# A change to a kernel

A Trainium2 kernel in raw Bass. Each change is traced through the code before it is run; then its result is given, and at the end why.

## The inputs

The reference program's inputs, by name, type and shape:

~~~text
x: float32 [8, 256, 512]
ctx_2048: float32 [8, 256, 512]
L0_attn_qkv_w: float32 [1536, 512]
L0_attn_qkv_b: float32 [1536]
L0_attn_gate_w: float32 [512, 512]
L0_attn_gate_b: float32 [512]
L0_attn_proj_w: float32 [512, 512]
L0_attn_proj_b: float32 [512]
L0_attn_norm_w: float32 [512]
L0_xattn_Wq: float32 [1024, 512]
L0_xattn_Wk: float32 [512, 128]
L0_xattn_Wv: float32 [512, 128]
L0_xattn_Wsk: float32 [512, 128]
L0_xattn_Wsv: float32 [512, 128]
L0_xattn_Wo: float32 [512, 512]
L0_ffn_base_w: float32 [512, 512]
L0_ffn_base_b: float32 [512]
L0_ffn_router_w: float32 [8, 512]
L0_ffn_router_b: float32 [8]
L0_ffn_lora_A: float32 [8, 512, 16]
L0_ffn_lora_B: float32 [8, 16, 512]
~~~

## The kernel

This version passes the check below. Parts that the changes do not touch are left out, as marked.

~~~python
from contextlib import ExitStack
import numpy as np
import concourse.bass as bass
from concourse import mybir
F32 = mybir.dt.float32
BF16 = mybir.dt.bfloat16
ALU = mybir.AluOpType
ACT = mybir.ActivationFunctionType
AX = mybir.AxisListType
P = 128
S = 32
NB, N, C = 8, 256, 512
T = N // P
KT = C // P
HA, DA = 16, 32
HT = P // DA
TOK = P // HA
GRP = P // TOK
HB, KVB, DB = 32, 8, 16
G = HB // KVB
WIN = 64
QB = N // S
# ... lines 23 to 29 stand in the diff
def constants():
    f = {}
    f["eye"] = np.eye(P)
    f["ones"] = np.ones((P, P))
    f["ramp"] = np.broadcast_to(np.arange(E, 0, -1.0), (P, E))
    f["neghalf"] = np.full((P, 2), -0.5)
    f["halfm"] = np.tile(np.kron(np.eye(2), np.ones((DB, 1))), (4, 1))
# ... lines 37 to 39 left out
    sel = np.zeros((HT, S, HT, P))
# ... lines 41 to 48 left out
    tokhot, other = np.zeros((HT, S, P)), np.zeros((HT, S, 4, P))
# ... lines 50 to 54 left out
    b["rep"] = np.tile(np.tile(np.eye(S), (1, G)), (4, 1))
# ... lines 56 to 92 left out
    def pack(d):
        at, cols = {}, 0
        for name, a in d.items():
            at[name] = (cols, a.shape[1]); cols += a.shape[1]
        return at, np.concatenate(list(d.values()), axis=1).astype(np.float32)
    return pack(f), pack(b)
def program(nc, d, out):
    (f_at, f_arr), (b_at, b_arr) = constants()
    ctx = ExitStack()
    with ctx:
        def sb(name, shape, dt=F32):
            return ctx.enter_context(nc.sbuf_tensor(name, shape, dt))
# ... lines 105 to 115 left out
        class Chain:
# ... lines 117 to 121 left out
            def link(self, ins):
                self.k += 1
                ins.then_inc(self.s.sem, 1)
                self.eng.wait_ge(self.s.sem, self.s.per * self.b + self.k)
# ... lines 126 to 128 left out
        CB = b_at["maxp0"][0]
# ... lines 130 to 132 left out
        eye, ones, ramp, neghalf, halfm = fc("eye"), fc("ones"), fc("ramp"), fc("neghalf"), fc("halfm")
        eyeb, rep = bc("eye"), bc("rep")
        key = bc("key").rearrange("p (c n) -> p c n", c=2)
        tri = bc("tri").rearrange("p (b q) -> p b q", b=2)
        slopes = bc("slopes").rearrange("p (f n) -> p f n", f=2)
        places = bc("places").rearrange("p (c n) -> p c n", c=QB)
        side = bc("side").rearrange("p (j n) -> p j n", j=KB)
        sel = bc("sel").rearrange("p (c g) -> p c g", c=HT)
        tokhot, other = bc("tokhot"), bc("other")
        mask_nat = bc("mask_nat").rearrange("p (c n) -> p c n", c=2)
# ... lines 143 to 160 left out
        xq_t = sb("xq_t", [P, KT, N], BF16)
# ... lines 162 to 165 left out
        k8 = sb("k8", [P, T, S, HA])
        v8t = [nat[:, t, t, :].rearrange("p (j d) -> p j d", j=GRP) for t in range(T)]
        kv_bd = sb("kv_bd", [P, KT, P])
        p_a = sb("p_a", [P, HA, P])
        max_a = sb("max_a", [P, 2, HT, HT])
# ... lines 171 to 176 stand in the diff
        out_a = sb("out_a", [P, T, C])
        q8 = sb("q8", [P, T, S, HA])
        stats = sb("stats", [P, T, 6])
        mv_a = sb("mv_a", [P, T, 2])
        rs_a = sb("rs_a", [P, 5, T])
        x1 = sb("x1", [P, T, C])
        x1_t = sb("x1_t", [P, KT, N])
# ... lines 184 to 191 stand in the diff
        maxt_b = sb("maxt_b", [P, 2, QB, P], BF16)
        p_b = sb("p_b", [P, 2, 4, 4 * P])
        o_nat = sb("o_nat", [P, G * QB, S])
        rinv_b = sb("rinv_b", [P, G * QB])
        on_b = sb("on_b", [P, G * QB, S])
        o_fb = sb("o_fb", [P, G, N])
# ... lines 198 to 201 left out
        x2_t = sb("x2_t", [P, KT, N])
# ... lines 203 to 209 left out
        ps = ctx.enter_context(nc.psum_tensor("ps", [P, 8, 512], F32))
        bank = lambda k: ps[:, k, :]
        bankb = lambda k: ps[:, k, :].bitcast(BF16)
# ... lines 213 to 239 left out
        kept = Signal("kept", 0)
        pkept = Signal("pkept", 0)
# ... lines 242 to 261 left out
        m_parts = Signal("m_parts", 2)
        m_turn = Signal("m_turn", 2)
        m_here = Signal("m_here", 2)
        st_full = Signal("st_full", 8)
        pa_here = Signal("pa_here", 2)
        oa_full = Signal("oa_full", 2)
# ... lines 268 to 287 left out
        ct_here = Signal("ct_here", 2)
        k_full = Signal("k_full", 1)
        k_here = Signal("k_here", 4)
        v_full = Signal("v_full", 1)
        v_here = Signal("v_here", 1)
# ... lines 293 to 297 left out
        q_here = Signal("q_here", 2)
        sb_full = Signal("sb_full", 16)
        sb_max = Signal("sb_max", 16)
        mb_parts = Signal("mb_parts", 2)
        mb_turn = Signal("mb_turn", 2)
        mb_here = Signal("mb_here", 2)
# ... lines 304 to 332 left out
        out1 = Signal("out1", 1)
# ... lines 334 to 337 left out
        ch = {n: Chain("ch_" + n, k) for n, k in dict(a1=2, a2=6, a2o=6, a3=4, a4=3, b2=6, b3=2, b4=3, c1=15, c2=3).items()}
        block = ctx.enter_context(nc.Block())
        xv = d["x"].rearrange("b (t p) c -> b p t c", p=P)
        cv = d["ctx_2048"].rearrange("b (t p) c -> b p t c", p=P)
# ... lines 342 to 347 stand in the diff
            return (0, 2, 3)[w] if b < 2 else 0
        def run(eng, stages, early=None, late=None, mix=None):
            def step(i):
                if early and i == -1:
# ... lines 352 to 356 left out
                for lag, stage in stages:
                    if 0 <= i - lag < NB:
# ... lines 359 to 362 left out
        def _(sp):
            rows = lambda w, n, k: w[n * P:(n + k) * P, :].rearrange("(a p) c -> p a c", p=P)
# ... lines 365 to 367 left out
            for n in range(2):
                sp.dma_start(raw[n], rows(d["L0_attn_qkv_w"], 4 * n, 4)).then_inc(raw_in[n].sem, 16)
            x_load(0)
            for n in range(2):
                sp.dma_start(raw_v[n], rows(d["L0_attn_qkv_w"], 8 + 2 * n, 2)).then_inc(v_in.sem, 16)
            sp.dma_start(cf[:, :], d["const_f"]).then_inc(cf_in.sem, 16)
            sp.dma_start(cb[:, P:], d["const_b"][:, P:CB]).then_inc(cb_in.sem, 16)
            sp.dma_start(qkv_bias[:, :], row(d["L0_attn_qkv_b"]).to_broadcast([P, 3 * C])).then_inc(bias_in.sem, 16)
            for n in range(2):
# ... lines 377 to 382 stand in the diff
                (maxq_b[:, :, :, :, :].rearrange("p f i r s -> p (f i r s)"), d["const_b"][:, CB + P:]),
# ... lines 384 to 395 stand in the diff
                sp.dma_start(wk_raw[:, n * KT:(n + 1) * KT, :],
                             d["L0_xattn_" + w].rearrange("(k p) n -> p k n", p=P)).then_inc(mix_in.sem, 16)
            for n, w in enumerate(("Wsv", "Wv")):
                sp.dma_start(wkv[:, 2 + n, :, :], d["L0_xattn_" + w].rearrange("(k p) n -> p k n", p=P)).then_inc(wv_in.sem, 16)
            def late():
                sp.wait_ge(signed.sem, 4)
                sp.wait_ge(summed.sem, 4)
                for n in range(2):
                    sp.dma_start(raw_base[n], rows(d["L0_ffn_base_w"], 2 * n, 2)).then_inc(base_in.sem, 16)
                sp.dma_start(router_nat, d["L0_ffn_router_w"]).then_inc(rout_in.sem, 16)
            def mix():
                loads = []
                for k in range(KVB):
                    at = (k % 4) * S + (k // 4) * DB
# ... lines 410 to 416 left out
                for dst, src in loads:
                    sp.dma_start(dst, src).then_inc(late_in.sem, 16)
# ... lines 419 to 445 left out
        def _(pool):
# ... lines 447 to 460 left out
            def a1(b):
# ... lines 462 to 464 left out
                for t in range(T):
                    ins = pool.tensor_tensor(x_res[:, t, :], x_in[:, t, :], proj_bias[:, :], ALU.add)
# ... lines 467 to 481 left out
            def b4(b):
                vb_here(pool, b)
                pool.tensor_tensor(rs_b[:, 1, :], rs_b[:, 0, :], neghalf, ALU.pow).then_inc(rb_here.sem, 1)
            def c1(b):
                x2_turn(pool, b)
                for t in range(T):
                    ins = pool.tensor_tensor(z_c[:, t, :], x2[:, t, :], base_bias[:, :], ALU.add)
# ... lines 489 to 494 left out
        def _(act):
            act.dma_start(cb[:, 0:P], d["const_b"][:, 0:P]).then_inc(eye_in.sem, 16)
# ... lines 497 to 499 left out
            def turned_keep(n):
                act.wait_ge(turned.sem, n + 1)
                act.activation(qkv_sign[:, :, n * C:(n + 1) * C].rearrange("p k (j o) -> p k j o", j=4),
                               ps[:, 2 * n:2 * n + 2, :].bitcast(BF16).rearrange("p b (k j o) -> p (b k) j o", k=2, j=4),
                               ACT.Copy).then_inc(kept.sem, 1)
# ... lines 505 to 515 left out
            def base_keep(b, part):
# ... lines 517 to 519 left out
                if part == 0:
                    act.activation(rl[:, :, 0:E], ps[:, 4, 0:KT * E].rearrange("p (k e) -> p k e", e=E), ACT.Copy).then_inc(kept.sem, 1)
                act.activation(base_t[:, 2 * part:2 * part + 2, :], ps[:, 6:8, :], ACT.Copy).then_inc(kept.sem, 1)
            def b1_mix(b):
# ... lines 524 to 534 left out
            def a1(b):
                xq_turn(act, b)
                pr_full.before(act, b)
                act.activation(xq_t[:, :, :].rearrange("p k (t n) -> p t k n", t=T),
                               bankb(0).rearrange("p (t k n) -> p t k n", t=T, k=KT), ACT.Copy).then_inc(xq_here.sem, 1)
            def a1_state(b):
                kv_full(act, b)
                for s in range(HT):
                    ins = act.activation(kv_bd[s * S:(s + 1) * S, :, s * S:(s + 1) * S],
                                          bank(0)[s * S:(s + 1) * S, :].rearrange("p (k n) -> p k n", k=KT)[:, :, s * S:(s + 1) * S], ACT.Copy)
                ins.then_inc(kv_here.sem, 1)
            def a1_q(b):
                qt_turn(act, b)
                act.activation(q_t[:, :, :], bank(1).rearrange("p (k n) -> p k n", k=KT), ACT.Copy).then_inc(qt_here.sem, 1)
            def a1_v(b):
                vt_turn(act, b)
                for t in range(T):
                    act.activation(v8t[t].rearrange("p (c a) d -> p a c d", a=HT),
# ... lines 553 to 564 stand in the diff
                               accum_out=st_a[:, 3, t:t + 1]).then_inc(sq_here.sem, 1)
            def a3_t(b):
                oq_turn(act, b)
                act.activation(xq_t[:, :, :].rearrange("p k (t n) -> p t k n", t=T),
                               bankb(0).rearrange("p (t k n) -> p t k n", t=T, k=KT), ACT.Copy).then_inc(oq_here.sem, 1)
            def norm_apply(z, rs, row, dst, t):
                return act.activation(dst[:, t, :], z[:, t, :], ACT.Identity, scale=rs[:, row + 1, t:t + 1], bias=rs[:, row + 2, t:t + 1])
            def a4(b, t):
                    sa_here(act, b)
                    x2_here.before(act, b)
                    norm_apply(out_a, rs_a, 2, x1, t).then_inc(x1_here.sem, 1)
# ... lines 576 to 583 left out
            def b1_x1(b, t):
                    x1_turn(act, b, t + 1)
                    act.activation(x1_t[:, :, t * P:(t + 1) * P], bank(6 + t).rearrange("p (k n) -> p k n", k=KT),
                                   ACT.Copy).then_inc(x1t_here.sem, 1)
            def b1_c(b, t):
                    c_turn(act, b, t + 1)
                    act.activation(c_t[:, :, t * P:(t + 1) * P], bank(6 + t).rearrange("p (k n) -> p k n", k=KT),
                                   ACT.Copy).then_inc(ct_here.sem, 1)
            def b1_kc(b):
                kc_full(act, b)
                k_here.before(act, b)
                act.activation(kc_b[:, :], bank(0)[:, 0:N], ACT.Copy).then_inc(kc_here.sem, 1)
            def b1_k(b, src):
                if src:
# ... lines 598 to 603 stand in the diff
                    act.activation(k_b[:, half, :, src, :],
                                   (kc_b[:, :], bank(6)[:, 0:N])[src].rearrange("p (c k) -> p c k", c=QB), ACT.Copy,
                                   scale=halfm[:, half:half + 1]).then_inc(k_here.sem, 1)
            def b1_v(b):
                v_full(act, b)
                act.activation(v_b[:, :, :, 0:DB], bank(7).rearrange("p (j g d) -> p j g d", j=KB, g=KVB), ACT.Copy).then_inc(v_here.sem, 1)
            def b1_qc(b, n):
                qc_full(act, b, n + 1)
                q_here.before(act, b)
                act.activation(qc_b[:, n, :], bank(0), ACT.Copy).then_inc(qc_here.sem, 1)
            def b2(b, half):
                mb_turn(act, b, half + 1)
                act.activation(maxt_b[:, half, :, :], bankb(4).rearrange("p (i n) -> p i n", i=QB), ACT.Copy).then_inc(mb_here.sem, 1)
            def b3(b, m):
# ... lines 618 to 624 left out
                act.activation(p_b[:, j % 2, :, 0:cols], ps[:, 4:8, 0:cols], ACT.Exp, scale=DB ** -0.5).then_inc(pb_here.sem, 1)
            def c1_x2(b, t):
                    x2_turn(act, b, t + 1)
                    act.activation(x2_t[:, :, t * P:(t + 1) * P], bank(1).rearrange("p (k n) -> p k n", k=KT),
                                   ACT.Copy).then_inc(x2t_here.sem, 1)
            def c1(b):
                lg_here(act, b)
                act.activation(g_c[:, 2, :, :], g_c[:, 1, :, :], ACT.Exp).then_inc(ex_here.sem, 1)
            def c2(b):
                gm_turn(act, b)
                act.activation(gm_t[:, :, :], bank(1)[:, 0:2 * P].rearrange("p (t n) -> p t n", t=T), ACT.Copy).then_inc(gmt_here.sem, 1)
# ... lines 636 to 644 stand in the diff
        def _(pe):
            pe.wait_ge(eye_in.sem, 16)
            def sign_turn(n):
                for k in range(KT):
                    for j in range(4):
                        mm = pe.transpose(bankb(2 * n + k // 2)[:, (k % 2) * C + j * P:(k % 2) * C + (j + 1) * P],
                                          sgn[n % 2][:, j, k * P:(k + 1) * P], eyeb)
# ... lines 652 to 656 left out
            pe.wait_ge(kept.sem, 1)
            def early():
# ... lines 659 to 662 left out
                pe.matmul(bank(1)[:, 0:4], ones, abs_sums[:, 0:4], start=True, stop=True).then_inc(total.sem, 1)
                pe.wait_ge(cb_in.sem, 16)
            def late():
                pe.wait_ge(signed.sem, 6)
                sign_turn(3)
# ... lines 668 to 674 stand in the diff
                if not (isinstance(b, int) and b == 0):
                    return
                if part == 0:
# ... lines 678 to 683 stand in the diff
                else:
                    pe.wait_ge(kept.sem, 5)
                for k in (2 * part, 2 * part + 1):
                    for j in range(4):
                        mm = pe.transpose(bank(6 + k % 2)[:, j * P:(j + 1) * P], raw_base[j // 2][:, j % 2, k * P:(k + 1) * P], eye)
                mm.then_inc(turned.sem, 1)
            def keep_on(b, alone, n):
                if isinstance(b, int) and b == alone:
                    for _ in range(n):
                        pe.matmul(bank(0 if alone else 5), eyeb, bc("sel"), start=True, stop=True)
# ... lines 694 to 700 left out
            def a1_qkv(b, t, which=range(3)):
                for w in which:
                    n = 3 * t + w
                    if isinstance(b, int) and b == 0:
                        pe.wait_ge(kept.sem, min(n, 2) + 1)
# ... lines 706 to 732 left out
            def a1_state(b):
# ... lines 734 to 739 left out
            def a1_v(b, t):
                if t == 0:
                    qt_here(pe, b)
                    kv_here(pe, b)
                    if not (isinstance(b, int) and b < 2):
                        ob_read(pe, b - 2)
                keep_on(b, 0, 4)
                t8_here(pe, b, 3 * t + 3)
                carried(pe, "pe")
                for j in range(GRP):
                    c, a = j // HT, j % HT
                    mm = pe.transpose(bank(a)[:, (t * 4 + c) * DA:(t * 4 + c + 1) * DA],
                                      v8[a * S:(a + 1) * S, c * TOK:(c + 1) * TOK, :].rearrange("p n h -> p (n h)"),
# ... lines 753 to 781 stand in the diff
                    for c in quarters:
# ... lines 783 to 804 stand in the diff
                        for f in range(KT):
                            mm = pe.matmul(bank(2)[:, f * P:(f + 1) * P], q_t[:, f, :], kv_bd[:, f, :], start=True, stop=True)
                        mm.then_inc(rec_full.sem, 1)
            def a3_t(b):
                keep_on(b, 0, 8)
                o_round(pe, b)
                kc_here(pe, b)
                for t in range(T):
                    for k in range(KT):
                        mm = pe.transpose(bankb(0)[:, t * C + k * P:t * C + (k + 1) * P], xq[:, t, k * P:(k + 1) * P], eyeb)
# ... lines 815 to 837 left out
            def b1_c(b, t):
                if t == 0:
                    if isinstance(b, int) and b == 0:
                        pe.wait_ge(pkept.sem, 1)
                        pe.wait_ge(kept.sem, 6)
# ... lines 843 to 848 left out
            def b1_qc(b, n, ks):
# ... lines 850 to 870 left out
            def b1_q(b, n, ks):
# ... lines 872 to 880 left out
            def b1_k(b):
# ... lines 882 to 885 left out
            def b1_v(b, js):
                if isinstance(b, int) and b == 0:
                    pe.wait_ge(wv_in.sem, 32)
                x1t_here(pe, b)
                for j in js:
                    for k in range(KT):
                        for n in range(4):
                            c, src = n // 2, n % 2
                            at = 2 * S * j + S * c
                            mm = pe.matmul(bank(7)[n * S:(n + 1) * S, j * P:(j + 1) * P], (c_t, x1_t)[src][:, k, at:at + S],
                                           wkv[:, 2 + src, k, :], start=(k == 0), stop=(k == KT - 1))
                if KB - 1 in js:
# ... lines 898 to 936 stand in the diff
                for i in range(QB):
                    mm = pe.transpose(bankb(4)[:, i * P:(i + 1) * P], maxq_b[:, half, i, :, :].rearrange("p r s -> p (r s)"), eyeb)
                mm.then_inc(mb_turn.sem, 1)
            def b3_s(b, m):
                half, j = m // KB, m % KB
                keep_on(b, NB - 1, 4)
                if m == 0:
                    mb_here(pe, b)
                    sb_max(pe, b)
# ... lines 946 to 951 left out
                for r in range(4):
                    at = slice(r * S, r * S + 10)
# ... lines 954 to 962 left out
            def b3_w(b, m):
                half, j = m // KB, m % KB
# ... lines 965 to 976 left out
            def b4(b, t, n):
# ... lines 978 to 1010 left out
            def c2(b, t, half):
# ... lines 1012 to 1019 left out
                for k in (2 * half, 2 * half + 1):
# ... lines 1021 to 1024 left out
            of = lambda f, n: lambda b: f(b, n)
            of = lambda f, *n: lambda b: f(b, *n)
            run(pe, [(C_, of(b3_s, 0)), (A, of(a1_qkv, 1, [0])), (C_, of(b3_s, 1)), (A, of(a1_qkv, 1, [1])), (C_, of(b3_w, 0)),
                     (C_, of(b3_s, 2)), (A, of(a1_qkv, 1, [2])), (C_, of(b3_w, 1)), (C_, of(b3_s, 3)), (C_, of(b3_w, 2)), (C_, of(b3_s, 4)),
# ... lines 1029 to 1038 stand in the diff
                     (A, of(a3, 0)), (C_, of(c2, 0, 0)), (B, of(b2_max, 0)), (A, of(a3, 1)), (B, of(b2, 1, 0)), (NEXT, a1),
                     (B, of(b2, 1, 1)), (C_, of(c2, 0, 1)), (C_, of(c2_lora, 0)), (B, of(b2, 1, 2)), (NEXT, of(a1_qkv, 0, [0])), (C_, of(c2, 1, 0)),
                     (B, of(b2, 1, 3)), (NEXT, of(a1_qkv, 0, [1])), (C_, of(c2, 1, 1)), (C_, of(c2_lora, 1)), (B, of(b2_max, 1)), (NEXT, of(a1_qkv, 0, [2]))], early, late)
        @block.vector
        def _(dve):
            def a0_max(b):
# ... lines 1045 to 1048 left out
                c.link(dve.tensor_scalar(st_a[:, 0, :], st_a[:, 7, :], 1e-5, None, ALU.max))
# ... lines 1050 to 1072 left out
            def late():
# ... lines 1074 to 1077 left out
                dve.tensor_copy(proj_sign[:, :, :].rearrange("p k (j o) -> p k j o", j=4),
                                ps[:, 6:8, :].bitcast(BF16).rearrange("p b (k j o) -> p (b k) j o", k=2, j=4)).then_inc(pkept.sem, 1)
            def proj_scale(b):
# ... lines 1081 to 1092 left out
            def a0_round(b):
# ... lines 1094 to 1096 left out
                dve.tensor_scalar(xq[:, :, :], y_a, MAGIC, MAGIC, ALU.add, ALU.subtract).then_inc(x_round.sem, 1)
            def a3_round(b):
# ... lines 1099 to 1101 left out
                dve.tensor_scalar(xq[:, :, :], y_a, MAGIC, MAGIC, ALU.add, ALU.subtract).then_inc(o_round.sem, 1)
            def a1_nat(b, t, which=range(3)):
                for w in which:
                    qkv_full(dve, b, 3 * t + w + 1)
                    dve.scalar_tensor_tensor(nat[:, t, w, :], bank(nat_bank(b, w)), st_a[:, 2, t:t + 1], qkv_bias[:, w * C:(w + 1) * C],
                                             ALU.mult, ALU.add).then_inc(nat_here.sem, 1)
            def a1_t8(b, t, which):
                for w in which:
                    dst = (q8[:, t, :, :], k8[:, t, :, :], v8[:, :, :])[w]
# ... lines 1111 to 1113 left out
                    dve.transpose(dst.rearrange("p n h -> p h n"), nat[:, t, w, :].rearrange("p (h d) -> p h d", d=DA)).then_inc(t8_here.sem, 1)
            def a2_max(b, t):
                    c = ch["a2"]
                    if t == 0:
# ... lines 1118 to 1133 stand in the diff
                    c = ch["a2o"]; c.start(dve, b, 3 * t + 2 * part)
                    if part == 0:
                        if t == 0:
# ... lines 1137 to 1144 stand in the diff
                    ins = dve.tensor_tensor(out_a[:, t, :].rearrange("p (h d) -> p h d", d=DA),
                                            out_a[:, t, :].rearrange("p (h d) -> p h d", d=DA),
                                            rinv_a[:, :].unsqueeze(2).to_broadcast([P, HA, DA]), ALU.mult)
                    if t == 0:
                        ins.then_inc(outa_here.sem, 1)
                    else:
                        ins.then_inc(out1.sem, 1)
                        c.end()
            def a2_rec(b):
                    out1(dve, b)
                    rec_full(dve, b)
                    dve.tensor_tensor(out_a[:, 1, :], bank(2), out_a[:, 1, :], ALU.add).then_inc(outa_here.sem, 1)
            def a3_ms(b):
                sq_here(dve, b)
                dve.tensor_scalar(rs_a[:, 0, :], st_a[:, 3, :], 1.0 / C, EPS_RMS, ALU.mult, ALU.add).then_inc(ms_here.sem, 1)
            def a3(b, part):
                c = ch["a3"]; c.start(dve, b, part)
                if part == 0:
                    rms_here(dve, b)
                    for t in range(T):
                        ins = dve.scalar_tensor_tensor(out_a[:, t, :], out_a[:, t, :], rs_a[:, 1, t:t + 1], norm_w[:, :], ALU.mult, ALU.mult)
# ... lines 1166 to 1173 left out
            def a3_z(b, t):
                    x_kept(dve, b)
                    pr_full(dve, b, t + 1)
                    dve.scalar_tensor_tensor(out_a[:, t, :], bank(0), st_a[:, 6, t:t + 1], x_res[:, t, :], ALU.mult, ALU.add).then_inc(za_here.sem, 1)
# ... lines 1178 to 1187 left out
            def norm_shift(b, mv, rs, row, rstd, done):
                rstd(dve, b)
                dve.scalar_tensor_tensor(rs[:, row + 2, :], mv[:, :, 0], -1.0, rs[:, row + 1, :], ALU.mult, ALU.mult).then_inc(done.sem, 1)
# ... lines 1191 to 1199 left out
            def b1_q(b, n):
# ... lines 1201 to 1203 left out
                dve.tensor_tensor(q_b[:, :, 2 * n:2 * n + 2, :].rearrange("p i h q -> p h i q"), cols(bank(4 + n)), cols(qc_b[:, n, :]),
                                  ALU.add).then_inc(q_here.sem, 1)
            def b2(b, half, pair, n):
# ... lines 1207 to 1213 left out
                    ins.then_inc(sb_max.sem, 1)
            def b2_max(b, half):
# ... lines 1216 to 1224 left out
                dve.tensor_tensor(part[2], m1, part[1], ALU.subtract).then_inc(mb_parts.sem, 1)
                if half:
                    c.end()
            half = G * QB // 2
# ... lines 1229 to 1235 left out
            def b3_on(b, r):
# ... lines 1237 to 1241 left out
                dve.tensor_tensor(on_b[:, :, r * DB:(r + 1) * DB], o_nat[:, :, 0:DB],
                                  rinv_b[:, :].unsqueeze(2).to_broadcast([P, G * QB, DB]), ALU.mult).then_inc(on_here.sem, 1)
                if r:
                    c.end()
            def b3_of(b, n):
                        on_here(dve, b)
                        dve.transpose(o_fb[:, 2 * n:2 * n + 2, :].rearrange("p h (i q) -> p (h i) q", q=S),
                                      on_b[:, n * half:(n + 1) * half, :]).then_inc(of_here.sem, 1)
            def b4_z(b, t):
                wo_full(dve, b, t + 1)
                dve.tensor_tensor(x1[:, t, :], bank(4 + t), x1[:, t, :], ALU.add).then_inc(zb_here.sem, 1)
            def b4(b, part):
# ... lines 1254 to 1261 left out
            def c1(b):
# ... lines 1263 to 1269 left out
                dve.tensor_tensor(gr(1), gr(0), wide(0), ALU.subtract).then_inc(lg_here.sem, 1)
            def c1_top(b, part):
# ... lines 1272 to 1276 left out
                if part < 2:
                    at = (2, 5)[part]
# ... lines 1279 to 1293 left out
                dve.scalar_tensor_tensor(gr(10), gr(9), SCALING, wide(5), ALU.mult, ALU.mult).then_inc(g1.sem, 1); g1(dve, b, 3)
                gm_turn.before(dve, b)
                for t in range(T):
                    ins = dve.tensor_tensor(gm[:, t, :].rearrange("p (e r) -> p e r", e=E), pl[:, t, E:E + P].rearrange("p (e r) -> p e r", e=E),
# ... lines 1298 to 1309 left out
                if part == T:
                    c.end()
            def c2_y(b):
                norm_shift(b, mv_c, rs_c, 0, rc_here, sc_here)
# ... lines 1314 to 1322 stand in the diff
                      (B, of(b2_max, 0)), (A, of(a3_z, 0)), (NEXT, a0_round), (A, of(a4_stats, 0)), (A, of(a3_z, 1)), (B, of(b2, 1, 0, 0)),
                      (B, of(b2, 1, 0, 1)), (B, of(b2, 1, 1, 0)), (B, of(b2, 1, 1, 1)), (A, of(a4_stats, 1)), (C_, of(c2_z, 0)),
                      (B, of(b2, 1, 2, 0)), (B, of(b2, 1, 2, 1)), (NEXT, of(a1_nat, 0, (0,))), (B, of(b2, 1, 3, 0)), (B, of(b2, 1, 3, 1)),
                      (B, of(b2_max, 1)), (A, of(a4_stats, 2)), (NEXT, of(a1_nat, 0, (1,))), (C_, of(c2, 0)), (C_, of(c2_z, 1)),
                      (C_, of(c2, 1)), (NEXT, of(a1_t8, 0, (0,))), (NEXT, of(a1_nat, 0, (2,))), (C_, of(c2, 2)), (NEXT, of(a1_t8, 0, (1,))),
                      (C_, c2_y), (NEXT, of(a1_nat, 1, (0,))), (NEXT, of(a1_t8, 0, (2,))), (A, a4), (NEXT, of(a1_nat, 1, (1,))),
                      (NEXT, of(a1_nat, 1, (2,))), (B, of(b3, 0))], early, late)
# ... lines 1330 to 1347 left out
~~~

## The check

Each version is built for the chip and then run in the instruction-level simulator with its race detector on. The run must end, and the outputs must be finite and agree with the reference within bounds. A version can fail by a data race, a semaphore race, a deadlock, NaN or inf, wrong values, a read of memory that it has not written, or a refusal by the build. The simulator fills memory that was never written with NaN and refuses most reads of bytes that still belong to an earlier tile.

## Change 1, to the kernel above

~~~diff
--- before.py
+++ after.py
@@ -23,7 +23,7 @@
 KB = N // (2 * S)
 E, R = 8, 16
 SCALING = 2.0
-EARLY, LATE = 6, 1 + KVB + KT
+EARLY, LATE = 7, 1 + KVB + KT
 BIG = -1.0e30
 MAGIC = 12582912.0
 EPS_RMS, EPS_LN = 1e-6, 1e-5
@@ -171,6 +171,9 @@
         maxp_a = sb("maxp_a", [P, HT, S], BF16)
         piece = [maxp_a[:, :, p:3 * HT:3] for p in range(3)]
         maxt_a = sb("maxt_a", [P, P], BF16)
+        maxp_0 = sb("maxp_0", [P, HT, S], BF16)
+        piece_0 = [maxp_0[:, :, p:3 * HT:3] for p in range(3)]
+        maxt_0 = sb("maxt_0", [P, P], BF16)
         sum_a = sb("sum_a", [P, HA, DA])
         v8 = sum_a[:, :, :].rearrange("p a b -> p (a b)").rearrange("p (n h) -> p n h", h=HA)
         rinv_a = sb("rinv_a", [P, HA])
@@ -184,8 +187,10 @@
         c_t = sb("c_t", [P, KT, N])
         qc_b = sb("qc_b", [P, 2, 2 * N])
         kc_b = sb("kc_b", [P, N])
-        q_b = sb("q_b", [P, QB, G, S])
-        k_b = sb("k_b", [P, 2, QB, 2, S])
+        qk_b = sb("qk_b", [P, 2 * QB * G * S])
+        q_b = qk_b[:, 0:QB * G * S].rearrange("p (i g s) -> p i g s", i=QB, g=G)
+        k_b = qk_b[:, QB * G * S:].rearrange("p (f c s k) -> p f c s k", f=2, c=QB, s=2)
+        p_0 = qk_b[:, :].rearrange("p (a n) -> p a n", n=P)
         v_b = sb("v_b", [P, KB, KVB, S])
         max_b = sb("max_b", [P, 2, 2, QB, 4])
         maxq_b = sb("maxq_b", [P, 2, QB, 4, S], BF16)
@@ -342,6 +347,10 @@
         ov = out.rearrange("b (t p) c -> b p t c", p=P)
         one = lambda v, b: v[bass.ds(b, 1), :, :, :].rearrange("a p t c -> p (a t) c")
         NEXT, A, B, C_, D_ = -1, 0, 1, 2, 3
+        def apart(b, t):
+            return isinstance(b, int) and b == 0 and t == 1
+        def a_bank(b, t):
+            return 4 if apart(b, t) else 0
         def ff_bank(b, t):
             return 2 + t if isinstance(b, int) and b == NB - 1 else 1
         def nat_bank(b, w):
@@ -377,6 +386,7 @@
                 sp.dma_start(raw_proj[n], rows(d["L0_attn_proj_w"], 2 * n, 2)).then_inc(proj_in.sem, 16)
             early_loads = [
                 (maxp_a[:, :, :], d["const_b"][:, CB:CB + P].rearrange("p (a s) -> p a s", a=HT)),
+                (maxp_0[:, :, :], d["const_b"][:, CB:CB + P].rearrange("p (a s) -> p a s", a=HT)),
                 (proj_bias[:, :], row(d["L0_attn_proj_b"]).to_broadcast([P, C])),
                 (norm_w[:, :], row(d["L0_attn_norm_w"]).to_broadcast([P, C])),
                 (router_bias[:, :], row(d["L0_ffn_router_b"]).to_broadcast([P, E])),
@@ -384,12 +394,12 @@
                 (base_bias[:, :], row(d["L0_ffn_base_b"]).to_broadcast([P, C])),
             ]
             assert len(early_loads) == EARLY
-            for dst, src in early_loads[:2]:
+            for dst, src in early_loads[:3]:
                 sp.dma_start(dst, src).then_inc(w_in.sem, 16)
             sp.wait_ge(signed.sem, 2)
             sp.wait_ge(summed.sem, 2)
             sp.dma_start(wq_raw, d["L0_xattn_Wq"].rearrange("(k p) n -> p k n", p=P)).then_inc(mix_in.sem, 16)
-            for dst, src in early_loads[2:]:
+            for dst, src in early_loads[3:]:
                 sp.dma_start(dst, src).then_inc(w_in.sem, 16)
             sp.wait_ge(turned.sem, 3)
             for n, w in enumerate(("Wsk", "Wk")):
@@ -553,12 +563,13 @@
                                    ps[:, 0:4, t * P:(t + 1) * P].rearrange("p a (c d) -> p a c d", c=4), ACT.Copy).then_inc(vt_here.sem, 1)
             def a2_m(b, t):
                 m_turn(act, b, t + 1)
-                act.activation(maxt_a[:, :], bankb(3)[:, 0:P], ACT.Copy).then_inc(m_here.sem, 1)
+                act.activation((maxt_0 if apart(b, t) else maxt_a)[:, :], bankb(a_bank(b, t) + 3)[:, 0:P], ACT.Copy).then_inc(m_here.sem, 1)
             def a2_x(b, t):
-                if t == 1:
+                if t == 1 and not apart(b, t):
                     oa_full(act, b, 1)
                 st_full(act, b, 4 * t + 4)
-                act.activation(p_a[:, :, :].rearrange("p (a h) n -> p a (h n)", a=HT), ps[:, 0:HT, :], ACT.Exp, scale=DA ** -0.5).then_inc(pa_here.sem, 1)
+                dst = p_0 if apart(b, t) else p_a
+                act.activation(dst[:, :, :].rearrange("p (a h) n -> p a (h n)", a=HT), ps[:, a_bank(b, t):a_bank(b, t) + HT, :], ACT.Exp, scale=DA ** -0.5).then_inc(pa_here.sem, 1)
             def a3_sq(b, t):
                 outa_here(act, b, t + 1)
                 act.activation(nat[:, t, 0, :], out_a[:, t, :], ACT.Square,
@@ -598,6 +609,8 @@
                     k_full(act, b)
                 else:
                     kc_here(act, b)
+                    if isinstance(b, int) and b == 0:
+                        oa_full(act, 0)
                     if not (isinstance(b, int) and b == 0):
                         pb_here(act, b - 1)
                 for half in range(2):
@@ -636,9 +649,9 @@
             of = lambda f, n: lambda b: f(b, n)
             of = lambda f, *n: lambda b: f(b, *n)
             run(act, [(C_, of(b3, 2)), (C_, of(b3, 3)), (C_, of(b3, 4)), (C_, of(b3, 5)), (C_, of(b3, 6)), (C_, of(b3, 7)), (B, of(b1_k, 0)),
-                      (B, of(b1_qc, 1)), (A, a1_q), (A, a1_state), (A, a1_v), (A, of(a2_m, 0)), (A, of(a2_x, 0)), (A, of(base_keep, 0)), (A, of(base_keep, 1)), (A, b1_mix),
+                      (B, of(b1_qc, 1)), (A, a1_q), (A, a1_state), (A, a1_v), (A, of(a2_m, 0)), (A, of(a2_x, 0)), (A, b1_mix),
                       (C_, of(b4_x2, 0)), (C_, of(b4_x2, 1)), (B, of(a4, 0)), (B, of(a4, 1)), (B, of(b1_x1, 0)), (B, of(b1_x1, 1)),
-                      (A, of(a3_sq, 0)), (B, b1_v), (A, of(a2_m, 1)), (B, of(b1_k, 1)), (A, of(a2_x, 1)), (A, of(b1_c, 0)), (A, of(b1_c, 1)),
+                      (A, of(a3_sq, 0)), (B, b1_v), (A, of(a2_m, 1)), (B, of(b1_k, 1)), (A, of(a2_x, 1)), (A, of(base_keep, 0)), (A, of(base_keep, 1)), (A, of(b1_c, 0)), (A, of(b1_c, 1)),
                       (A, of(a3_sq, 1)), (C_, of(c1_x2, 0)), (C_, of(c1_x2, 1)), (C_, c1), (A, of(b1_qc, 0)), (A, b1_kc), (A, a3_t),
                       (C_, c2), (B, of(b2, 0)), (NEXT, a1), (B, of(b2, 1)), (B, of(b3, 0)), (B, of(b3, 1)), (C_, c2_y)], early, late)
         @block.tensor
@@ -668,7 +681,7 @@
             def proj_total(b):
                 if not (isinstance(b, int) and b == 0):
                     return
-                pe.wait_ge(kept.sem, 3)
+                out1(pe, 0)
                 pe.wait_ge(summed.sem, 6)
                 pe.matmul(bank(4)[:, 0:2], ones, abs_sums[:, 4:6], start=True, stop=True).then_inc(total.sem, 1)
             def base_turn(b, part):
@@ -678,6 +691,7 @@
                     pe.wait_ge(pkept.sem, 1)
                     pe.wait_ge(scaled.sem, 4)
                     pe.wait_ge(rout_in.sem, 16)
+                    out1(pe, 0)
                     for k in range(KT):
                         pe.transpose(bank(4)[:, k * E:(k + 1) * E], router_nat[0:E, k * P:(k + 1) * P], eye[0:E, 0:E])
                     pe.wait_ge(base_in.sem, 32)
@@ -753,29 +767,31 @@
                                       eye[a * S:(a + 1) * S, a * S:(a + 1) * S])
                 mm.then_inc(vt_turn.sem, 1)
             def a2_s(b, t, quarters):
-                    keep_on(b, 0, 8 if t else 4)
+                    keep_on(b, 0, 0 if t else 4)
                     t8_here(pe, b)
                     if 0 in quarters:
                         if t == 0:
                             vt_here(pe, b)
+                        elif apart(b, t):
+                            pe.wait_ge(kept.sem, 3)
+                            pe.wait_ge(pkept.sem, 1)
                         else:
                             outa_here(pe, b, 1)
                         for a in range(HT):
                             rows = slice(a * S, (a + 1) * S)
-                            pe.matmul(bank(a), tokhot[rows, :], other[rows, :], start=True, stop=False)
+                            pe.matmul(bank(a_bank(b, t) + a), tokhot[rows, :], other[rows, :], start=True, stop=False)
                     for c in quarters:
                         toks = slice(c * TOK, (c + 1) * TOK)
                         for a in range(HT):
                             rows = slice(a * S, (a + 1) * S)
-                            mm = pe.matmul(bank(a)[:, c * P:(c + 1) * P], q8[rows, t, toks, :].rearrange("p n h -> p (n h)"),
+                            mm = pe.matmul(bank(a_bank(b, t) + a)[:, c * P:(c + 1) * P], q8[rows, t, toks, :].rearrange("p n h -> p (n h)"),
                                            k8[rows, t, toks, :].rearrange("p n h -> p (n h)"), start=False, stop=(c == HT - 1))
                             if c == HT - 1 and a % 2:
                                 mm.then_inc(s_full.sem, 1)
             def a2_m(b, t):
-                    keep_on(b, 0, 11)
                     m_parts(pe, b, t + 1)
                     carried(pe, "pe")
-                    pe.transpose(bankb(3)[:, 0:P], maxp_a[:, :, :].rearrange("p a s -> p (a s)"), eyeb).then_inc(m_turn.sem, 1)
+                    pe.transpose(bankb(a_bank(b, t) + 3)[:, 0:P], (maxp_0 if apart(b, t) else maxp_a)[:, :, :].rearrange("p a s -> p (a s)"), eyeb).then_inc(m_turn.sem, 1)
             def a2_x(b, t, quarters):
                     if 0 in quarters:
                         m_here(pe, b, t + 1)
@@ -783,22 +799,22 @@
                         toks = slice(c * TOK, (c + 1) * TOK)
                         for a in range(HT):
                             rows = slice(a * S, (a + 1) * S)
-                            pe.matmul(bank(a)[:, c * P:(c + 1) * P], sel[rows, c, :], maxt_a[rows, :], start=(c == 0), stop=False)
+                            pe.matmul(bank(a_bank(b, t) + a)[:, c * P:(c + 1) * P], sel[rows, c, :], (maxt_0 if apart(b, t) else maxt_a)[rows, :], start=(c == 0), stop=False)
                         for a in range(HT):
                             rows = slice(a * S, (a + 1) * S)
-                            mm = pe.matmul(bank(a)[:, c * P:(c + 1) * P], k8[rows, t, toks, :].rearrange("p n h -> p (n h)"),
+                            mm = pe.matmul(bank(a_bank(b, t) + a)[:, c * P:(c + 1) * P], k8[rows, t, toks, :].rearrange("p n h -> p (n h)"),
                                            q8[rows, t, toks, :].rearrange("p n h -> p (n h)"), start=False, stop=(c == HT - 1))
                             if c == HT - 1:
                                 mm.then_inc(st_full.sem, 1)
             def a2_v(b, t):
-                    keep_on(b, 0, 6)
                     pa_here(pe, b, t + 1)
+                    src = p_0 if apart(b, t) else p_a
                     for c in range(4):
                         for a in range(HT):
-                            pe.matmul(bank(0)[a * S:(a + 1) * S, c * P:(c + 1) * P], v8t[t][:, c * HT + a, :],
-                                      p_a[:, a * HT + c, :], start=True, stop=True)
+                            pe.matmul(bank(a_bank(b, t))[a * S:(a + 1) * S, c * P:(c + 1) * P], v8t[t][:, c * HT + a, :],
+                                      src[:, a * HT + c, :], start=True, stop=True)
                         for a in range(HT):
-                            mm = pe.matmul(bank(1)[a * S:(a + 1) * S, c * P:(c + 1) * P], ones[:, 0:S], p_a[:, a * HT + c, :],
+                            mm = pe.matmul(bank(a_bank(b, t) + 1)[a * S:(a + 1) * S, c * P:(c + 1) * P], ones[:, 0:S], src[:, a * HT + c, :],
                                            start=True, stop=True)
                     mm.then_inc(oa_full.sem, 1)
             def a2_rec(b):
@@ -898,39 +914,43 @@
                     mm.then_inc(v_full.sem, 1)
             strip = [slice(r * S, (r + 1) * S) for r in range(4)]
             def b2(b, half, pair):
-                keep_on(b, NB - 1, (0, 0, 6, 6, 4, 4, 2, 2)[4 * half + pair])
-                if pair:
+                alone = isinstance(b, int) and b == NB - 1
+                if pair == 0:
+                    if half:
+                        mb_here(pe, b, 1)
+                    else:
+                        q_here(pe, b)
+                        k_here(pe, b)
+                        v_here(pe, b)
+                        if not alone:
+                            ct_here(pe, b + 1)
+                elif not alone:
                     sb_max(pe, b, 8 * half + 2 * pair)
-                elif half:
-                    mb_here(pe, b, 1)
-                else:
-                    q_here(pe, b)
-                    k_here(pe, b)
-                    v_here(pe, b)
-                    if not (isinstance(b, int) and b + 1 >= NB):
-                        ct_here(pe, b + 1)
                 seen = [(i, slice(max(i - 2, 0), i + 1)) for i in (2 * pair, 2 * pair + 1)]
                 o = lambda r, i, n: bank(4 + r)[:, (i % 2) * N:(i % 2) * N + 2 * n * S].rearrange("p (c k) -> p c k", c=n)
-                for i, keys in seen:
-                    n = min(i, 2) + 1
-                    for r in range(4):
-                        pe.matmul(bank(4 + r)[:, (i % 2) * N:(i % 2) * N + 2 * n * S], q_b[strip[r], i, :, :].rearrange("p h q -> p (h q)"),
-                                  k_b[strip[r], half, keys, :, :].rearrange("p c s k -> p (c s k)"),
-                                  start=(i % 2 == 0), stop=False, skip_group_check=True)
-                for i, keys in seen:
-                    n = min(i, 2) + 1
-                    for r in range(4):
-                        at = slice(r * S, r * S + 3)
-                        pe.matmul(bank(4 + r)[:, (i % 2) * N:(i % 2) * N + 2 * n * S], slopes[at, half, :], places[at, keys, :], start=False, stop=False, skip_group_check=True)
-                for i, keys in seen:
-                    n = min(i, 2) + 1
-                    for r in range(4):
-                        if i < 2:
-                            mm = pe.matmul(o(r, i, n)[:, i, :], rep[strip[r], :], mask_nat[strip[r], 1, :], start=False, stop=True, skip_group_check=True)
-                        else:
-                            mm = pe.matmul(o(r, i, n)[:, 0:3:2, :], rep[strip[r], :], mask_nat[strip[r], :, :], start=False, stop=True, skip_group_check=True)
-                        if i % 2 and r % 2:
-                            mm.then_inc(sb_full.sem, 1)
+                for strips in ((range(2), range(2, 4)) if alone else (range(4),)):
+                    if alone and pair:
+                        sb_max(pe, b, 8 * half + 2 * pair - 1 + strips[0] // 2)
+                    for i, keys in seen:
+                        n = min(i, 2) + 1
+                        for r in strips:
+                            pe.matmul(bank(4 + r)[:, (i % 2) * N:(i % 2) * N + 2 * n * S], q_b[strip[r], i, :, :].rearrange("p h q -> p (h q)"),
+                                      k_b[strip[r], half, keys, :, :].rearrange("p c s k -> p (c s k)"),
+                                      start=(i % 2 == 0), stop=False, skip_group_check=True)
+                    for i, keys in seen:
+                        n = min(i, 2) + 1
+                        for r in strips:
+                            at = slice(r * S, r * S + 3)
+                            pe.matmul(bank(4 + r)[:, (i % 2) * N:(i % 2) * N + 2 * n * S], slopes[at, half, :], places[at, keys, :], start=False, stop=False, skip_group_check=True)
+                    for i, keys in seen:
+                        n = min(i, 2) + 1
+                        for r in strips:
+                            if i < 2:
+                                mm = pe.matmul(o(r, i, n)[:, i, :], rep[strip[r], :], mask_nat[strip[r], 1, :], start=False, stop=True, skip_group_check=True)
+                            else:
+                                mm = pe.matmul(o(r, i, n)[:, 0:3:2, :], rep[strip[r], :], mask_nat[strip[r], :, :], start=False, stop=True, skip_group_check=True)
+                            if i % 2 and r % 2:
+                                mm.then_inc(sb_full.sem, 1)
             def b2_max(b, half):
                 keep_on(b, NB - 1, 3)
                 mb_parts(pe, b, half + 1)
@@ -1029,10 +1049,10 @@
                      (C_, of(b3_w, 3)), (B, of(b1_qc, 1, range(2))), (C_, of(b3_s, 5)), (C_, of(b3_w, 4)), (C_, of(b3_s, 6)),
                      (C_, of(b3_w, 5)), (C_, of(b3_s, 7)), (C_, of(b3_w, 6)), (C_, of(b3_w, 7)), (B, of(b1_qc, 1, range(2, KT))),
                      (A, a1_qt), (A, a1_state), (A, of(a1_v, 0)), (C_, of(b4, 0, 0)), (A, of(a1_v, 1)), (C_, of(b4, 0, 1)),
-                     (A, of(a2_s, 0, range(HT))), (C_, of(b4, 1, 0)), (C_, of(b4, 1, 1)), (A, of(a2_m, 0)), (A, proj_total), (A, of(a2_x, 0, range(HT))), (A, of(base_turn, 0)), (A, of(base_turn, 1)),
+                     (A, of(a2_s, 0, range(HT))), (C_, of(b4, 1, 0)), (C_, of(b4, 1, 1)), (A, of(a2_m, 0)), (A, of(a2_x, 0, range(HT))),
                      (A, of(a2_v, 0)), (B, of(b1_x1, 0)), (B, of(b1_x1, 1)), (B, of(b1_v, range(2))), (A, of(a2_s, 1, range(HT))),
                      (B, of(b1_q, 1, range(2))), (B, of(b1_v, range(2, KB))), (A, of(a2_m, 1)), (B, b1_k), (A, of(a2_x, 1, range(HT))),
-                     (A, of(b1_c, 0)), (B, of(b1_q, 0, range(2))), (A, of(a2_v, 1)), (A, a2_rec), (A, of(b1_c, 1)),
+                     (B, of(b1_q, 0, range(2))), (A, of(a2_v, 1)), (A, a2_rec), (A, proj_total), (A, of(base_turn, 0)), (A, of(base_turn, 1)), (A, of(b1_c, 0)), (A, of(b1_c, 1)),
                      (B, of(b1_q, 0, range(2, KT))), (B, of(b1_q, 1, range(2, KT))), (C_, of(c1_x2, 0)), (B, of(b2, 0, 0)),
                      (C_, of(c1_x2, 1)), (A, of(b1_qc, 0, range(2))), (B, of(b2, 0, 1)), (C_, of(c1, 0)), (C_, of(c1, 1)),
                      (A, of(b1_qc, 0, range(2, KT))), (B, of(b2, 0, 2)), (A, b1_kc), (A, a3_t), (B, of(b2, 0, 3)), (C_, c2_gates),
@@ -1118,16 +1138,18 @@
                         c.start(dve, b)
                         if isinstance(b, int) and b == 0:
                             dve.wait_ge(w_in.sem, W_IN)
+                    at = a_bank(b, t)
+                    part = piece_0 if apart(b, t) else piece
                     for n in range(2):
                         s_full(dve, b, 2 * t + n + 1)
                         dve.tensor_reduce(max_a[:, 0, 2 * n:2 * n + 2, :],
-                                          ps[:, 2 * n:2 * n + 2, :].rearrange("p a (c n) -> p a c n", c=HT),
+                                          ps[:, at + 2 * n:at + 2 * n + 2, :].rearrange("p a (c n) -> p a c n", c=HT),
                                           AX.X, ALU.max).then_inc(s_max.sem, 1)
                     s_max(dve, b, 2 * t + 2)
-                    c.link(dve.tensor_scalar(piece[0], max_a[:, 0, :, :], -1.0, None, ALU.mult))
-                    c.link(dve.scalar_tensor_tensor(max_a[:, 1, :, :], max_a[:, 0, :, :], -1.0, piece[0], ALU.mult, ALU.subtract))
-                    c.link(dve.tensor_copy(piece[1], max_a[:, 1, :, :]))
-                    dve.tensor_tensor(piece[2], max_a[:, 1, :, :], piece[1], ALU.subtract).then_inc(m_parts.sem, 1)
+                    c.link(dve.tensor_scalar(part[0], max_a[:, 0, :, :], -1.0, None, ALU.mult))
+                    c.link(dve.scalar_tensor_tensor(max_a[:, 1, :, :], max_a[:, 0, :, :], -1.0, part[0], ALU.mult, ALU.subtract))
+                    c.link(dve.tensor_copy(part[1], max_a[:, 1, :, :]))
+                    dve.tensor_tensor(part[2], max_a[:, 1, :, :], part[1], ALU.subtract).then_inc(m_parts.sem, 1)
                     if t:
                         c.end()
             def a2_out(b, t, part):
@@ -1137,8 +1159,8 @@
                             x1_here.before(dve, b)
                         oa_full(dve, b, t + 1)
                         back = lambda k: bank(k).rearrange("p (n h) -> p h n", h=HA)
-                        c.link(dve.transpose(sum_a[:, :, :], back(1)))
-                        dve.transpose(out_a[:, t, :].rearrange("p (h d) -> p h d", d=DA), back(0)).then_inc(c.s.sem, 1)
+                        c.link(dve.transpose(sum_a[:, :, :], back(a_bank(b, t) + 1)))
+                        dve.transpose(out_a[:, t, :].rearrange("p (h d) -> p h d", d=DA), back(a_bank(b, t))).then_inc(c.s.sem, 1)
                         return
                     c.s(dve, b, 3 * t + 2)
                     c.link(dve.reciprocal(rinv_a[:, :], sum_a[:, :, 0]))
@@ -1314,9 +1336,9 @@
             of = lambda f, *n: lambda b: f(b, *n)
             of = lambda f, *n: lambda b: f(b, *n)
             run(dve, [(A, of(a1_t8, 1, (0,))), (NEXT, a0), (A, of(a1_t8, 1, (1,))), (C_, of(b3_on, 0)), (C_, of(b3, 1)), (C_, of(b3_on, 1)),
-                      (C_, of(b3_of, 0)), (C_, of(b3_of, 1)), (A, of(a1_t8, 1, (2,))), (A, of(a2_max, 0)), (A, proj_scale), (C_, of(b4_z, 0)),
+                      (C_, of(b3_of, 0)), (C_, of(b3_of, 1)), (A, of(a1_t8, 1, (2,))), (A, of(a2_max, 0)), (C_, of(b4_z, 0)),
                       (C_, of(b4, 0)), (C_, of(b4_z, 1)), (C_, of(b4, 1)), (C_, of(b4, 2)), (C_, b4_x2), (A, of(a2_out, 0, 0)),
-                      (A, of(a2_out, 0, 1)), (A, of(a2_max, 1)), (A, of(a2_out, 1, 0)), (A, of(a2_out, 1, 1)), (A, a2_rec), (B, of(b1_q, 0)),
+                      (A, of(a2_out, 0, 1)), (A, of(a2_max, 1)), (A, of(a2_out, 1, 0)), (A, of(a2_out, 1, 1)), (A, proj_scale), (A, a2_rec), (B, of(b1_q, 0)),
                       (A, a3_ms), (B, of(b1_q, 1)), (A, of(a3, 0)), (B, of(b2, 0, 0, 0)), (B, of(b2, 0, 0, 1)), (A, of(a3, 1)),
                       (B, of(b2, 0, 1, 0)), (B, of(b2, 0, 1, 1)), (C_, c1), (A, a3_round), (C_, of(c1_top, 0)), (C_, of(c1_top, 1)),
                       (B, of(b2, 0, 2, 0)), (B, of(b2, 0, 2, 1)), (C_, of(c1_top, 2)), (B, of(b2, 0, 3, 0)), (B, of(b2, 0, 3, 1)),
~~~

### Trace

**1. Hunks in order.**
- `EARLY` goes 6 to 7. New buffers are `maxp_0`, `piece_0` and `maxt_0`. `q_b` and `k_b` become views of one `qk_b`, and `p_0` aliases all of it.
- `apart` and `a_bank` send batch 0, t=1 to banks 4-7.
- SP gets one more load, with slices `[:3]` and `[3:]`.
- Act: `a2_m` and `a2_x` choose buffers, `b1_k` gains `oa_full(act, 0)`, `base_keep` moves behind `a2_x(1)`.
- PE: `proj_total` and `base_turn` wait on `out1` and move behind `a2_rec`. `a2_s` swaps its wait for batch 0. Several `keep_on` calls go. `b2` splits its strips in batch 7. `b1_c(0)` moves behind `a2_rec`.
- DVE: `a2_max` and `a2_out` follow the banks, and `proj_scale` moves behind `a2_out(1,1)`.

**2. Shapes.** `qk_b` holds 2·8·4·32 = 2048 floats. `q_b` takes 8·4·32 = 1024. `k_b` takes 2·8·2·32 = 1024. `p_0` is 2048/128 = 16 = `HA` rows of 128, the shape of `p_a`. Net growth is 256 + 256 bytes per partition; the total cannot be formed from what is printed.

**3. Load count.** Six entries stood in the list: `maxp_a`, `proj_bias`, `norm_w`, `router_bias`, `maxq_b`, `base_bias`. The seventh matches the assert. `[:3]` still ends at `proj_bias`. `maxp_0` is loaded before its use if `W_IN` follows `EARLY`; its definition is left out. The DVE wait on it stands in the t=0 call, ahead of the t=1 writes to `piece_0`.

**4. Are banks 4-7 free at `a2_s(0, 1)`?** Banks 4-5 held sign turn 2, read by Act `turned_keep(2)`, the third `kept` increment. Banks 6-7 held turn 3, read by DVE into `proj_sign` with `pkept`. The new waits `kept >= 3` and `pkept >= 1` name exactly these reads. `keep_on` writes bank 5 in batch 0, but only from PE, and earlier.

**5. Could a `keep_on` spoil bank 5 while t=1 is live?** At step 0 the PE stages from `a2_s(1)` to `a2_rec` are `a2_s`, `a2_m`, `a2_x`, `a2_v`, `a2_rec`. B stages do not run, and `keep_on(b, 0, 0 if t else 4)` is empty for t=1. The calls in `a2_m` and `a2_v` are gone. The next one, in `a3_t`, comes after `out1(pe, 0)`.

**6. The t=1 round in batch 0.** PE writes banks 4-7, and `s_full` reaches 3 and 4. DVE reduces `at + 2n` = 4-5 and 6-7, then `m_parts` = 2. PE turns `maxp_0` into bank 7, Act copies it to `maxt_0`, `m_here` = 2. PE rebuilds 4-7 with `start=(c == 0)`, so each bank's bits are cleared once. `st_full` = 8, Act writes `p_0`, `pa_here` = 2, PE writes banks 4 and 5, `oa_full` = 2, DVE transposes 5 and 4. Each access has its semaphore.

**7. The removed wait `outa_here(pe, b, 1)`.** It protected banks 0 and 1 from being overwritten while DVE read them, and `p_a` was protected by `oa_full(act, b, 1)`. Now t=1 touches neither. `a2_rec` writes bank 2, last read by Act's t=0 exponent, and `a2_v(0)` waited for `pa_here` = 1. The next writer of bank 0 is behind `proj_total`, which waits `out1`; DVE has finished both transposes by then through `c.s(dve, b, 3 * t + 2)`.

**8. `p_0` against `q_b` and `k_b`.** The first `k_b` write for b=0 is Act's `b1_k(0, 0)` at step 1. It now waits `oa_full` = 2, so PE has read `p_0`. The first `q_b` write is DVE's `b1_q`, behind `a2_out(1,0)` with `oa_full(dve, 0, 2)`. Both also follow Act's write through `pa_here`. `k_b` is then written for both halves and both `src`, so no `p_0` value survives into `b2`.

**9. Bank 4 chain.** `a2_out(1,1)` gives `out1`. PE: `a2_v(1)`, `a2_rec`, `proj_total` into bank 4, `total`. DVE: `proj_scale`, then `a2_rec`. `rec_full` is issued by PE before `proj_total`, and `out1` by DVE before `proj_scale`, so no cycle forms. `base_turn(0)` waits `scaled >= 4`, then writes bank 4 and banks 6-7; the exponent that read 6-7 ended before `pa_here` = 2. The bodies of `proj_scale` and `b1_mix` are left out.

**10. Act order at step 0.** `a3_sq(0)`, `a2_m(1)`, `a2_x(1)`, `base_keep(0)`, `base_keep(1)`, `b1_c`. `kept` still counts 3, then 4 and 5, then 6. PE `base_turn(1)` waits 5, and `b1_c(0)` waits 6 behind both turns. `a3_sq(0)` needs `outa_here` = 1 from DVE, which depends only on `a2_v(0)`; that no longer stands behind `base_turn`.

**11. `b1_c(0)` later for every batch.** PE: `a2_x(1)`, `b1_q`, `a2_v(1)`, `a2_rec`, `b1_c(0)`, `b1_c(1)`. Act does `a2_x(1)` before `b1_c`, so `pa_here` never waits on `c_turn`. `b1_v`, which reads `c_t`, and `b1_k` remain earlier on PE.

**12. `b2` in batch 7.** For pair 1, half 0: strips 0-1 wait `sb_max` = 1, strips 2-3 wait 2. For pair 3, half 1: 13 and 14. The two DVE reductions per pair should be banks 4-5 then 6-7; their lines are left out, but `sb_full` rises after r=1 and r=3, the same split. Per bank the order stays: even i with start, odd i without, slopes, mask. Sixteen increments remain. Half 1 pair 0 keeps `mb_here(pe, b, 1)`, and `b2_max` waited `mb_parts` behind all readers of 4-7.

**13. Does the longer life of `raw_base`, `router_nat` and `abs_sums`, or early use of the `q_b` space, hit an alias?** `raw_base` is loaded after `signed` and `summed` reach 4, hence over staging space. Where those views lie is left out. Between the old and the new `base_turn` place, `out_a`, `sum_a`, `nat[:, 0, 0]` and `p_0` are written. This stays open on unseen lines, with no printed evidence of overlap.

**14. Weighing.** Printed lines close the banks, counts and orders. The riskiest new access is Act's write of `p_0` over `qk_b`, and its later reuse is closed by `oa_full(act, 0)` and `oa_full(dve, b, t + 1)`. What remains is a possible race through staging aliases. The forecast is a pass.

Verdict before the run: it passes the check (chance of passing: 77 in 100).

### Result

The version passed the check.

## Why change 1 passed

A near version deadlocked:

~~~text
DeadlockException: Deadlock detected!
simulate(): machine quiescent with 21 timeline(s) still parked — deadlock:
  core 0 I-1452: parked on SemWait { wait: SyncWait { sync_type: semaphore, id: 212, ant_name: Some("out1"), wait_mode: sem_ge_imm, wait_value: Some(1), wait_reg: None }, receive_overhead_ns: 12 }
  core 0 I-175: parked on SemWait { wait: SyncWait { sync_type: semaphore, id: 150, ant_name: Some("ms_here"), wait_mode: sem_ge_imm, wait_value: Some(1), wait_reg: None }, receive_overhead_ns: 35 }
[cut]
~~~

From that version to this one:

~~~diff
--- before.py
+++ after.py
@@ -650,7 +650,7 @@
             of = lambda f, *n: lambda b: f(b, *n)
             run(act, [(C_, of(b3, 2)), (C_, of(b3, 3)), (C_, of(b3, 4)), (C_, of(b3, 5)), (C_, of(b3, 6)), (C_, of(b3, 7)), (B, of(b1_k, 0)),
-                      (B, of(b1_qc, 1)), (A, a1_q), (A, a1_state), (A, a1_v), (A, of(a2_m, 0)), (A, of(a2_x, 0)), (A, of(base_keep, 0)), (A, of(base_keep, 1)), (A, b1_mix),
+                      (B, of(b1_qc, 1)), (A, a1_q), (A, a1_state), (A, a1_v), (A, of(a2_m, 0)), (A, of(a2_x, 0)), (A, b1_mix),
                       (C_, of(b4_x2, 0)), (C_, of(b4_x2, 1)), (B, of(a4, 0)), (B, of(a4, 1)), (B, of(b1_x1, 0)), (B, of(b1_x1, 1)),
-                      (A, of(a3_sq, 0)), (B, b1_v), (A, of(a2_m, 1)), (B, of(b1_k, 1)), (A, of(a2_x, 1)), (A, of(b1_c, 0)), (A, of(b1_c, 1)),
+                      (A, of(a3_sq, 0)), (B, b1_v), (A, of(a2_m, 1)), (B, of(b1_k, 1)), (A, of(a2_x, 1)), (A, of(base_keep, 0)), (A, of(base_keep, 1)), (A, of(b1_c, 0)), (A, of(b1_c, 1)),
                       (A, of(a3_sq, 1)), (C_, of(c1_x2, 0)), (C_, of(c1_x2, 1)), (C_, c1), (A, of(b1_qc, 0)), (A, b1_kc), (A, a3_t),
                       (C_, c2), (B, of(b2, 0)), (NEXT, a1), (B, of(b2, 1)), (B, of(b3, 0)), (B, of(b3, 1)), (C_, c2_y)], early, late)
@@ -1050,8 +1050,8 @@
                      (C_, of(b3_w, 5)), (C_, of(b3_s, 7)), (C_, of(b3_w, 6)), (C_, of(b3_w, 7)), (B, of(b1_qc, 1, range(2, KT))),
                      (A, a1_qt), (A, a1_state), (A, of(a1_v, 0)), (C_, of(b4, 0, 0)), (A, of(a1_v, 1)), (C_, of(b4, 0, 1)),
-                     (A, of(a2_s, 0, range(HT))), (C_, of(b4, 1, 0)), (C_, of(b4, 1, 1)), (A, of(a2_m, 0)), (A, proj_total), (A, of(a2_x, 0, range(HT))), (A, of(base_turn, 0)), (A, of(base_turn, 1)),
+                     (A, of(a2_s, 0, range(HT))), (C_, of(b4, 1, 0)), (C_, of(b4, 1, 1)), (A, of(a2_m, 0)), (A, of(a2_x, 0, range(HT))),
                      (A, of(a2_v, 0)), (B, of(b1_x1, 0)), (B, of(b1_x1, 1)), (B, of(b1_v, range(2))), (A, of(a2_s, 1, range(HT))),
                      (B, of(b1_q, 1, range(2))), (B, of(b1_v, range(2, KB))), (A, of(a2_m, 1)), (B, b1_k), (A, of(a2_x, 1, range(HT))),
-                     (A, of(b1_c, 0)), (B, of(b1_q, 0, range(2))), (A, of(a2_v, 1)), (A, a2_rec), (A, of(b1_c, 1)),
+                     (B, of(b1_q, 0, range(2))), (A, of(a2_v, 1)), (A, a2_rec), (A, proj_total), (A, of(base_turn, 0)), (A, of(base_turn, 1)), (A, of(b1_c, 0)), (A, of(b1_c, 1)),
                      (B, of(b1_q, 0, range(2, KT))), (B, of(b1_q, 1, range(2, KT))), (C_, of(c1_x2, 0)), (B, of(b2, 0, 0)),
                      (C_, of(c1_x2, 1)), (A, of(b1_qc, 0, range(2))), (B, of(b2, 0, 1)), (C_, of(c1, 0)), (C_, of(c1, 1)),
@@ -1337,7 +1337,7 @@
             of = lambda f, *n: lambda b: f(b, *n)
             run(dve, [(A, of(a1_t8, 1, (0,))), (NEXT, a0), (A, of(a1_t8, 1, (1,))), (C_, of(b3_on, 0)), (C_, of(b3, 1)), (C_, of(b3_on, 1)),
-                      (C_, of(b3_of, 0)), (C_, of(b3_of, 1)), (A, of(a1_t8, 1, (2,))), (A, of(a2_max, 0)), (A, proj_scale), (C_, of(b4_z, 0)),
+                      (C_, of(b3_of, 0)), (C_, of(b3_of, 1)), (A, of(a1_t8, 1, (2,))), (A, of(a2_max, 0)), (C_, of(b4_z, 0)),
                       (C_, of(b4, 0)), (C_, of(b4_z, 1)), (C_, of(b4, 1)), (C_, of(b4, 2)), (C_, b4_x2), (A, of(a2_out, 0, 0)),
-                      (A, of(a2_out, 0, 1)), (A, of(a2_max, 1)), (A, of(a2_out, 1, 0)), (A, of(a2_out, 1, 1)), (A, a2_rec), (B, of(b1_q, 0)),
+                      (A, of(a2_out, 0, 1)), (A, of(a2_max, 1)), (A, of(a2_out, 1, 0)), (A, of(a2_out, 1, 1)), (A, proj_scale), (A, a2_rec), (B, of(b1_q, 0)),
                       (A, a3_ms), (B, of(b1_q, 1)), (A, of(a3, 0)), (B, of(b2, 0, 0, 0)), (B, of(b2, 0, 0, 1)), (A, of(a3, 1)),
                       (B, of(b2, 0, 1, 0)), (B, of(b2, 0, 1, 1)), (C_, c1), (A, a3_round), (C_, of(c1_top, 0)), (C_, of(c1_top, 1)),
~~~

The cross-engine order in batch 0 is the easiest thing to break. `proj_total` now begins with `out1(pe, 0)`, because bank 4 holds the t=1 round. `out1` is raised only at the end of DVE's `a2_out(1, 1)`, which needs `oa_full` = 2 from PE's `a2_v(1)`.

The passing PE list has `(A, of(a2_v, 1)), (A, a2_rec), (A, proj_total)`, so the producer is issued before the wait. DVE runs `a2_out(1, 1)` before `proj_scale`, and Act runs `a2_x(1)` before `base_keep`. No circle remains.

The near version left `proj_total` between `a2_m(0)` and `a2_x(0)`. PE queued its wait ahead of both `a2_v` stages that must feed it. The message shows this: I-1452 is parked on `out1` with value 1. I-175, parked on `ms_here`, is likely a follower, since DVE's `a3_ms` comes after `a2_out(1, 1)`.

Moving PE alone would probably still hang (not run). Act's `base_keep(0)` would stand before `a2_m(1)`, and DVE's `proj_scale`, which likely waits `total`, before `a2_out`.

The rule comes from the code and message: a wait must not precede, on its own queue, the work that leads to its increment.

On a chip. No chip run of this version is shown, and a pass in the simulator leaves that open.

The trace in hindsight. The forecast was right. Step 9 decided it, tracing `out1`, `total` and `rec_full` across PE and DVE; step 10 did the same for Act and `base_keep`. The counts hold on recount: `kept` 3, 4, 5, 6, `oa_full` 2, and `sb_max` 1, 2, 13, 14. Steps 3, 9, 11, 12 and 13 rested partly on left-out lines: `W_IN`, the bodies of `proj_scale`, `b1_mix` and PE's `b1_k`, DVE's `b2` reductions, and the staging views. The pass settles these doubts, staging aliases included, for the simulator only.

To carry over. When a stage gains a wait because its PSUM bank was reused, trace that semaphore back to its producer. Check that no engine's stage list puts the wait, or a stage depending on it, ahead of the work that raises it.
